# A change to a kernel

A Trainium2 kernel in Tile for eight cores. Each change is traced through the code before it is run; then its result is given, and at the end why.

## The inputs

From the reference program:

~~~python
kernel_name = 'mk_adaln_d1_jaxref_r8_dc4506'
_drawn_inputs = setup_float32
def setup_float32(seed: int=0):
    np.random.seed(seed)
    _w = jnp.asarray
    def _L0_attn_setup():
        import jax, jax.numpy as jnp
        import numpy as np
        HEADS = 16
        KV_HEADS = 4
        DIM_HEAD = 128
        DIM = 256
        ROPE_BASE = 10000.0
        def rotate_half(t):
            t1, t2 = jnp.split(t, 2, axis=-1)
            return jnp.concatenate((-t2, t1), axis=-1)
        def apply_rotary(t, cos, sin):
            return t * cos + rotate_half(t) * sin
        key = jax.random.key(0)
        ks = jax.random.split(key, 6)
        b, n = (4, 128)
        s = 1.0 / np.sqrt(DIM)
        x = jax.random.normal(ks[0], (b, n, DIM), dtype=jnp.float32)
        Wq = jax.random.normal(ks[1], (DIM, HEADS * DIM_HEAD), dtype=jnp.float32) * s
        Wk = jax.random.normal(ks[2], (DIM, KV_HEADS * DIM_HEAD), dtype=jnp.float32) * s
        Wv = jax.random.normal(ks[3], (DIM, KV_HEADS * DIM_HEAD), dtype=jnp.float32) * s
        Wo = jax.random.normal(ks[4], (HEADS * DIM_HEAD, DIM), dtype=jnp.float32) * s
        head_scale = 1.0 + 0.02 * jax.random.normal(ks[5], (1, HEADS, 1, 1), dtype=jnp.float32)
        return {'x': x, 'Wq': Wq, 'Wk': Wk, 'Wv': Wv, 'Wo': Wo, 'head_scale': head_scale}
    _L0_attn_in = _L0_attn_setup()
    def _L0_ffn_setup():
        import jax, jax.numpy as jnp
        import numpy as np
        TOP_K = 4
        key = jax.random.key(0)
        ks = jax.random.split(key, 5)
        H, I, E = (256, 96, 32)
        s = 0.02
        return {'hidden_states': jax.random.normal(ks[0], (1, 128, H), jnp.float32), 'router_w': jax.random.normal(ks[1], (E, H), jnp.float32) * s, 'gate_w': jax.random.normal(ks[2], (E, I, H), jnp.float32) * s, 'up_w': jax.random.normal(ks[3], (E, I, H), jnp.float32) * s, 'down_w': jax.random.normal(ks[4], (E, H, I), jnp.float32) * s}
    _L0_ffn_in = _L0_ffn_setup()
    _L0_c = _w((lambda *s: np.random.randn(*s).astype(np.float32) * 0.05)(4, 256))
    _L0_wmod = _w((lambda *s: np.random.randn(*s).astype(np.float32) * 0.05)(256, 6 * 256) * 256 ** (-0.5))
    _d = {'L0_attn_x': _L0_attn_in['x'], 'L0_attn_Wq': _L0_attn_in['Wq'], 'L0_attn_Wk': _L0_attn_in['Wk'], 'L0_attn_Wv': _L0_attn_in['Wv'], 'L0_attn_Wo': _L0_attn_in['Wo'], 'L0_attn_head_scale': _L0_attn_in['head_scale'], 'L0_ffn_router_w': _L0_ffn_in['router_w'], 'L0_ffn_gate_w': _L0_ffn_in['gate_w'], 'L0_ffn_up_w': _L0_ffn_in['up_w'], 'L0_ffn_down_w': _L0_ffn_in['down_w'], 'L0_c': _L0_c, 'L0_wmod': _L0_wmod}
    _x0 = _d['L0_attn_x']
    _d['L0_attn_x'] = jax.random.normal(jax.random.fold_in(jax.random.key(0), 1), (4, 1024, 256), dtype=_x0.dtype)
    del _x0
    return _d
def setup_float32(seed=0):
    import zlib
    import numpy as np
    out = dict(_drawn_inputs(seed))
    spreads = {}
    factors = {'L0_attn_head_scale': 8.0,
     'L0_ffn_router_w': 8.0,
     'L0_ffn_gate_w': 8.0,
     'L0_ffn_up_w': 8.0,
     'L0_ffn_down_w': 8.0}
    for name, (base, spread) in spreads.items():
        noise = np.random.default_rng([zlib.crc32(name.encode()), seed]).standard_normal(out[name].shape)
        drawn = base * np.exp(spread * noise) if base else spread * noise
        out[name] = jnp.asarray(drawn.astype(out[name].dtype))
    for name, factor in factors.items():
        out[name] = (out[name] * factor).astype(out[name].dtype)
    return out
def setup_inputs():
    return {k: jnp.asarray(v).astype(jnp.bfloat16) for k, v in setup_float32(0).items()}
~~~

## The kernel

This version passes the check below.

~~~python
import numpy as np
import ml_dtypes
import concourse.bass as bass
import concourse.tile as tile
from concourse import mybir
BF = mybir.dt.bfloat16
F32 = mybir.dt.float32
FH = mybir.dt.float16
ACTF = mybir.ActivationFunctionType
OP = mybir.AluOpType
GROUPS = [list(range(8))]
CORES = ("core_a", "core_b", "hbm")
def input_shard_spec():
    return {
        "L0_attn_x": (("core_a", "core_b"), None, None),
        "L0_c": (("core_a", "core_b"), None),
        "L0_ffn_gate_w": (CORES, None, None),
        "L0_ffn_up_w": (CORES, None, None),
        "L0_ffn_down_w": (CORES, None, None),
    }
def _consts():
    ident = np.eye(128, dtype=np.float32)
    k = np.arange(128)[:, None]
    q = np.arange(128)[None, :]
    tri = (k <= q).astype(np.float32)
    masks = np.stack([np.ones((128, 128), np.float32), tri, np.zeros((128, 128), np.float32)], axis=1)
    inv = 1.0 / 10000.0 ** (np.arange(0, 128, 2, dtype=np.float32) / 128.0)
    fr = np.arange(1024, dtype=np.float32)[None, :] * inv[:, None].astype(np.float32)
    cos = np.concatenate([np.cos(fr), np.cos(fr)], 0)
    sin = np.concatenate([np.sin(fr), -np.sin(fr)], 0)
    small = np.concatenate([ident, masks.reshape(128, 384)], 1)
    table = np.concatenate([ident, cos, sin], 1)
    return small.astype(ml_dtypes.bfloat16), table.astype(np.float16)
def kernel(tc, ins, outs):
    nc = tc.nc
    out = outs[0]
    x, c = ins["L0_attn_x"], ins["L0_c"]
    Wq, Wk, Wv, Wo = (ins["L0_attn_" + n] for n in ("Wq", "Wk", "Wv", "Wo"))
    hs, rw = ins["L0_attn_head_scale"], ins["L0_ffn_router_w"]
    gw, uw, dw, wmod = ins["L0_ffn_gate_w"], ins["L0_ffn_up_w"], ins["L0_ffn_down_w"], ins["L0_wmod"]
    V, S, P, T = nc.vector, nc.scalar, nc.gpsimd, nc.tensor
    small_np, table_np = _consts()
    small_d = nc.inline_tensor(small_np, name="small_consts")
    table_d = nc.inline_tensor(table_np, name="rope_table")
    half = V.partition_id() % 2
    from contextlib import ExitStack
    with ExitStack() as st:
        con = st.enter_context(tc.sbuf_pool(name="con", bufs=1))
        wk = st.enter_context(tc.sbuf_pool(name="wk", bufs=3))
        ps = st.enter_context(tc.psum_pool(name="ps", bufs=3))
        dr = st.enter_context(tc.tile_pool(name="dr", bufs=1, space=bass.MemoryType.DRAM))
        mhalf = con.tile([128, 8], F32, name="mhalf")
        P.memset(mhalf[:], -0.5)
        warm = con.tile([128, 1], F32, name="warm")
        P.memset(warm[:], 1.0)
        P.tensor_tensor(warm[:], warm[:], mhalf[:, 0:1], OP.pow)
        dum = con.tile([128, 1], F32, name="dum")
        S.activation(dum[:], mhalf[:, 0:1], ACTF.Tanh)
        xs = con.tile([128, 8, 256], BF, name="xs")
        xv = x[0].rearrange("(t p) f -> p t f", p=128)
        tab0 = con.tile([128, 2176], FH, name="tab0")
        ident = tab0[:, 0:128]
        tab = tab0[:, 128:2176].rearrange("p (a n) -> p a n", a=2)
        cT = con.tile([128, 2], BF, name="cT")
        setup = con.tile([128, 6144], BF, name="setup", tag="D")
        wm = setup[:, 0:3072].rearrange("p (k n) -> p k n", k=2)
        wmv = wmod[:, :].rearrange("(k p) n -> p k n", p=128)
        wks = con.tile([128, 2, 512], BF, name="wks")
        wqs = con.tile([128, 2, 2048], BF, name="wqs", tag="A")
        wqv = Wq[:, :].rearrange("(k p) n -> p k n", p=128)
        wvs = con.tile([128, 2, 512], BF, name="wvs")
        sm = con.tile([128, 512], BF, name="sm")
        identb = sm[:, 0:128]
        ld = nc.sync.dma_start
        ld(out=xs[:, 0:4], in_=xv[:, 0:4])
        ld(out=cT[:], in_=c[0].rearrange("(k p) -> p k", p=128), allow_slow_non_contiguous=True)
        ld(out=xs[:, 4:8], in_=xv[:, 4:8])
        ld(out=wm[:, :, 0:512], in_=wmv[:, :, 0:512])
        ld(out=tab0[:, 0:128], in_=table_d[:, 0:128])
        ld(out=wks[:], in_=Wk[:, :].rearrange("(k p) n -> p k n", p=128))
        ld(out=wqs[:, :, 0:512], in_=wqv[:, :, 0:512])
        ld(out=tab0[:, 128:2176], in_=table_d[:, 128:2176])
        ld(out=wvs[:], in_=Wv[:, :].rearrange("(k p) n -> p k n", p=128))
        ld(out=sm[:], in_=small_d[:, :])
        ld(out=wqs[:, :, 512:1024], in_=wqv[:, :, 512:1024])
        ld(out=wqs[:, :, 1024:2048], in_=wqv[:, :, 1024:2048])
        ld(out=wm[:, :, 512:1536], in_=wmv[:, :, 512:1536])
        gn = setup[:, 3072:3840].rearrange("p (t h) -> p t h", t=3)
        ld(out=gn, in_=gw[:, :, :].rearrange("e i h -> (e i) h").rearrange("(t p) h -> p t h", p=128))
        un = setup[:, 3840:4608].rearrange("p (t h) -> p t h", t=3)
        ld(out=un, in_=uw[:, :, :].rearrange("e i h -> (e i) h").rearrange("(t p) h -> p t h", p=128))
        dn = setup[:, 4608:5376].rearrange("p (k e i) -> p k e i", k=2, e=4)
        for k in range(2):
            ld(out=dn[:, k], in_=dw[:, k * 128:(k + 1) * 128, :].rearrange("e p i -> p e i"))
        wos = con.tile([128, 16, 256], BF, name="wos")
        ld(out=wos[:], in_=Wo[:, :].rearrange("(h p) n -> p h n", p=128))
        hsb = con.tile([128, 16], BF, name="hsb")
        ld(out=hsb[:], in_=hs[0].rearrange("h a b -> (a b) h").broadcast_to([128, 16]))
        rn = con.tile([32, 256], BF, name="rn")
        ld(out=rn[:], in_=rw[:, :])
        def ptile(shape, dt, tag):
            return ps.tile(shape, dt, tag=tag, name=tag, bufs={"s": 3, "po": 2, "m": 2, "y": 1}[tag])
        mv = con.tile([128, 8, 2], F32, name="mv")
        rstd = con.tile([128, 8], F32, name="rstd")
        ve = con.tile([128, 8], F32, name="ve")
        xn = con.tile([128, 8, 256], FH, name="xn", tag="E")
        def emit_ln(t0):
            for t in range(t0, t0 + 4):
                s6 = wk.tile([128, 6], F32, name="s6", bufs=4)
                V.bn_stats(s6[:], xs[:, t])
                V.bn_aggr(mv[:, t], s6[:])
            sl = slice(t0, t0 + 4)
            V.tensor_scalar(ve[:, sl], mv[:, sl, 1], 1e-5, None, OP.add)
            P.tensor_tensor(rstd[:, sl], ve[:, sl], mhalf[:, sl], OP.pow)
        def emit_xn(t0):
            for t in range(t0, t0 + 4):
                last = V.tensor_scalar(xn[:, t], xs[:, t], mv[:, t, 0:1], rstd[:, t:t + 1], OP.subtract, OP.mult)
            return last
        emit_ln(0)
        cf = con.tile([128, 2], F32, name="cf")
        S.activation(cf[:], cT[:], ACTF.Tanh, scale=0.5)
        sc0 = con.tile([128, 2], F32, name="sc0")
        V.scalar_tensor_tensor(sc0[:], cf[:], 1.0, cT[:], OP.add, OP.mult)
        scb = con.tile([128, 2], BF, name="scb")
        V.tensor_scalar(scb[:], sc0[:], 0.5, None, OP.mult)
        mods = con.tile([128, 4, 2], F32, name="mods")
        c1a = con.tile([128, 2, 2], F32, name="c1a")
        def emit_mod(a0):
            pm = ptile([128, 4], F32, "m")
            for a in range(2):
                off = (0, 256, 768, 1024)[a0 + a]
                for m in range(2):
                    for k in range(2):
                        T.matmul(pm[:, a * 2 + m:a * 2 + m + 1], wm[:, k, off + m * 128:off + (m + 1) * 128], scb[:, k:k + 1], start=(k == 0), stop=(k == 1))
            V.tensor_copy(mods[:, a0:a0 + 2].rearrange("p a b -> p (a b)"), pm[:])
            V.tensor_scalar(c1a[:, a0 // 2], mods[:, a0 + 1], 1.0, None, OP.add)
        gates = con.tile([128, 2, 256], F32, name="gates")
        def emit_gates():
            scB = con.tile([128, 2, 128], BF, name="scB")
            V.tensor_copy(scB[:], scb[:].unsqueeze(2).broadcast_to([128, 2, 128]))
            for a, off in enumerate((512, 1280)):
                pg = ptile([128, 256], F32, "m")
                for k in range(2):
                    T.matmul(pg[:], scB[:, k], wm[:, k, off:off + 256], start=(k == 0), stop=(k == 1))
                sg = wk.tile([128, 256], F32, name="sg", tag="f32t")
                V.tensor_scalar(sg[:], pg[:], 0.0, 2.0, OP.is_ge, OP.mult)
                mg = wk.tile([128, 256], F32, name="mg", tag="f32t")
                V.tensor_scalar(sg[:], sg[:], -1.0, None, OP.add)
                V.tensor_tensor(mg[:], pg[:], sg[:], OP.mult)
                V.scalar_tensor_tensor(gates[:, a], mg[:], 0.25, sg[:], OP.max, OP.mult)
        hT = con.tile([128, 2, 1024], FH, name="hT")
        def emit_hT(hf):
            for k in range(2):
                pt = ptile([128, 4, 128], FH, "m")
                for i in range(4):
                    T.transpose(pt[:, i], xn[:, hf * 4 + i, k * 128:(k + 1) * 128], ident)
                if k == 0:
                    S.activation(hT[:, k, hf * 512:(hf + 1) * 512], pt[:].rearrange("p a b -> p (a b)"), ACTF.Identity, bias=mods[:, 0, k:k + 1], scale=c1a[:, 0, k:k + 1])
                else:
                    V.tensor_scalar(hT[:, k, hf * 512:(hf + 1) * 512], pt[:].rearrange("p a b -> p (a b)"), c1a[:, 0, k:k + 1], mods[:, 0, k:k + 1], OP.mult, OP.add)
        emit_mod(0)
        emit_ln(4)
        emit_xn(0)
        emit_hT(0)
        lastx = emit_xn(4)
        emit_hT(1)
        hq = con.tile([128, 2, 512], FH, name="hq")
        for k in range(2):
            V.tensor_copy(hq[:, k].rearrange("p (j q) -> p j q", j=4), hT[:, k].rearrange("p (j h q) -> p j h q", j=4, h=2)[:, :, bass.ds(half, 1), :].rearrange("p j h q -> p j (h q)"))
        tabq = con.tile([128, 2, 512], FH, name="tabq")
        msk = con.tile([128, 2, 128], BF, name="msk")
        xq = con.tile([128, 4, 256], BF, name="xq")
        with tc.issue_after(lastx.ins):
            for k in range(2):
                V.tensor_copy(tabq[:, k].rearrange("p (j q) -> p j q", j=4), tab[:, k].rearrange("p (j h q) -> p j h q", j=4, h=2)[:, :, bass.ds(half, 1), :].rearrange("p j h q -> p j (h q)"))
            V.tensor_copy(msk[:], sm[:, 128:512].rearrange("p (a q) -> p a q", a=3)[:, bass.ds(1 - half, 2), :])
            V.tensor_copy(xq[:], xs[:].rearrange("p (j h) f -> p j h f", h=2)[:, :, bass.ds(half, 1), :].rearrange("p j h f -> p j (h f)"))
        V1 = con.tile([128, 8, 4, 129], BF, name="V1", tag="B")
        P.memset(V1[:, :, :, 128:129], 1.0)
        def emit_v(t):
            pv = ptile([128, 512], F32, "m")
            for k in range(2):
                T.matmul(pv[:], hT[:, k, t * 128:(t + 1) * 128], wvs[:, k], start=(k == 0), stop=(k == 1))
            S.copy(V1[:, t, :, 0:128], pv[:].rearrange("p (g d) -> p g d", g=4))
        def rope(dst, src_ps, cos, sin):
            qb = wk.tile([128, 512], FH, name="qb")
            S.copy(qb[:], src_ps[:])
            t1 = wk.tile([128, 512], FH, name="t1")
            t2 = wk.tile([128, 512], FH, name="t2")
            P.tensor_tensor(t1[:], qb[:], cos, OP.mult)
            V.tensor_tensor(t2[0:64], qb[64:128], sin[64:128], OP.mult)
            V.tensor_tensor(t2[64:128], qb[0:64], sin[0:64], OP.mult)
            V.tensor_tensor(dst, t1[:].rearrange("p (j q) -> p j q", j=4), t2[:].rearrange("p (j q) -> p j q", j=4), OP.add)
        kT = con.tile([128, 4, 1024], FH, name="kT")
        qT = con.tile([128, 4, 4, 4, 128], FH, name="qT", tag="C")
        def emit_k(g, hf):
            pk = ptile([128, 512], F32, "m")
            for k in range(2):
                T.matmul(pk[:], wks[:, k, g * 128:(g + 1) * 128], hT[:, k, hf * 512:(hf + 1) * 512], start=(k == 0), stop=(k == 1))
            rope(kT[:, g, hf * 512:(hf + 1) * 512].rearrange("p (j q) -> p j q", j=4), pk, tab[:, 0, hf * 512:(hf + 1) * 512], tab[:, 1, hf * 512:(hf + 1) * 512])
        def emit_q(g, r):
            h = g * 4 + r
            pq = ptile([128, 512], F32, "m")
            for k in range(2):
                T.matmul(pq[:], wqs[:, k, h * 128:(h + 1) * 128], hq[:, k], start=(k == 0), stop=(k == 1))
            rope(qT[:, g, :, r, :], pq, tabq[:, 0], tabq[:, 1])
        wloc = con.tile([128, 2304], BF, name="wloc", tag="F")
        WF = con.tile([128, 8, 2304], BF, name="WF")
        def emit_wprep():
            for a, src in enumerate((gn, un)):
                for k in range(2):
                    pt = ptile([128, 384], BF, "m")
                    for m in range(3):
                        T.transpose(pt[:, m * 128:(m + 1) * 128], src[:, m, k * 128:(k + 1) * 128], identb)
                    V.tensor_copy(wloc[:, a * 768 + k * 384:a * 768 + (k + 1) * 384], pt[:])
            for k in range(2):
                pt = ptile([128, 384], BF, "m")
                dv = dn[:, k].rearrange("p e i -> p (e i)")
                for m in range(3):
                    T.transpose(pt[:, m * 128:(m + 1) * 128], dv[:, m * 128:(m + 1) * 128], identb)
                V.tensor_copy(wloc[:, 1536:2304].rearrange("p (m n) -> p m n", m=3)[:, :, k * 128:(k + 1) * 128], pt[:].rearrange("p (m n) -> p m n", m=3))
            with tc.collective(replica_groups=GROUPS, shared_outs=[WF[:]], sems=1) as cc:
                (recv,) = cc.sems
                inc = cc.remote_dma_broadcast_einops(WF[:], wloc[:], remote_sem=recv, repeat="R p f -> S p R f")
                cc.wait_inc(recv, inc, acquire=[WF[:]])
        rT = con.tile([128, 2, 32], BF, name="rT")
        def emit_misc():
            pt = ptile([128, 2, 32], BF, "m")
            for k in range(2):
                T.transpose(pt[:, k], rn[:, k * 128:(k + 1) * 128], identb[0:32, 0:32])
            V.tensor_copy(rT[:], pt[:])
            for q in range(4):
                sl = slice(q * 4, q * 4 + 4)
                V.tensor_tensor(wos[:, sl], wos[:, sl], hsb[:, sl].unsqueeze(2).broadcast_to([128, 4, 256]), OP.mult)
        oTs = {}
        SCALE = float(1.0 / np.sqrt(128.0))
        rlb = con.tile([128, 64], F32, name="rlb")
        def emit_s(j, g):
            n = 2 * (j + 1)
            pT = wk.tile([128, 8, 512], BF, name="pT", bufs=2)
            for kt in [n - 2, n - 1] + list(range(n - 2)):
                s = ptile([128, 512], F32, "s")
                T.matmul(s[:], kT[:, g, kt * 128:(kt + 1) * 128], qT[:, g, j].rearrange("p r q -> p (r q)"), start=True, stop=True)
                S.activation(pT[:, kt], s[:], ACTF.Exp, scale=SCALE)
                if kt == n - 1:
                    pm_ = pT[:, n - 2:n].rearrange("p a (r q) -> p a r q", r=4)
                    (P if j >= 2 else V).tensor_tensor(pm_, pm_, msk[:].unsqueeze(2).broadcast_to([128, 2, 4, 128]), OP.mult)
            return pT
        def emit_pv(j, g, pT):
            n = 2 * (j + 1)
            if g == 0:
                oTs[j] = con.tile([128, 16, 128], FH, name="oT", bufs=3)
            on = wk.tile([128, 512], FH, name="on")
            for pr in range(2):
                po = ptile([128, 2, 129], F32, "po")
                for r in range(2):
                    rr = pr * 2 + r
                    for kt in range(n):
                        T.matmul(po[:, r], pT[:, kt, rr * 128:(rr + 1) * 128], V1[:, kt, g], start=(kt == 0), stop=(kt == n - 1))
                c0 = (j * 16) + g * 4 + pr * 2
                rl = rlb[:, c0:c0 + 2].unsqueeze(2)
                V.reciprocal(rl, po[:, :, 128:129])
                V.tensor_tensor(on[:, pr * 256:(pr + 1) * 256].rearrange("p (r d) -> p r d", r=2), po[:, :, 0:128], rl.broadcast_to([128, 2, 128]), OP.mult)
            pt = ptile([128, 4, 128], FH, "m")
            for r in range(4):
                T.transpose(pt[:, r], on[:, r * 128:(r + 1) * 128], ident)
            S.copy(oTs[j][:, g * 4:(g + 1) * 4, :], pt[:])
        x1 = con.tile([128, 4, 256], F32, name="x1")
        h2T = con.tile([128, 2, 4, 128], FH, name="h2T")
        wT = con.tile([32, 512], BF, name="wT")
        def emit_post(j):
            pw = ptile([128, 256], F32, "m")
            for h in range(16):
                T.matmul(pw[:], oTs[j][:, h], wos[:, h], start=(h == 0), stop=(h == 15))
            ta = wk.tile([128, 256], F32, name="ta", tag="f32t")
            V.tensor_tensor(ta[:], pw[:], gates[:, 0], OP.mult)
            V.tensor_tensor(x1[:, j], ta[:], xq[:, j], OP.add)
            s6 = wk.tile([128, 6], F32, name="s6b")
            V.bn_stats(s6[:], x1[:, j])
            m2 = wk.tile([128, 2], F32, name="m2")
            V.bn_aggr(m2[:], s6[:])
            ve2 = wk.tile([128, 1], F32, name="ve2")
            V.tensor_scalar(ve2[:], m2[:, 1:2], 1e-5, None, OP.add)
            rs2 = wk.tile([128, 1], F32, name="rs2")
            P.tensor_tensor(rs2[:], ve2[:], mhalf[:, 0:1], OP.pow)
            xn2 = wk.tile([128, 256], FH, name="xn2")
            V.tensor_scalar(xn2[:], x1[:, j], m2[:, 0:1], rs2[:], OP.subtract, OP.mult)
            for k in range(2):
                pt = ptile([128, 128], FH, "m")
                T.transpose(pt[:], xn2[:, k * 128:(k + 1) * 128], ident)
                S.activation(h2T[:, k, j], pt[:], ACTF.Identity, bias=mods[:, 2, k:k + 1], scale=c1a[:, 1, k:k + 1])
            pr = ptile([128, 32], F32, "m")
            for k in range(2):
                T.matmul(pr[:], h2T[:, k, j], rT[:, k], start=(k == 0), stop=(k == 1))
            lg = wk.tile([128, 32], F32, name="lg")
            V.tensor_copy(lg[:], pr[:])
            t8 = wk.tile([128, 8], F32, name="t8")
            V.max(t8[:], lg[:])
            nm = wk.tile([128, 1], F32, name="nm")
            V.tensor_scalar(nm[:], t8[:, 0:1], -1.0, None, OP.mult)
            V.memset(t8[:, 4:8], -3.0e38)
            rep = wk.tile([128, 32], F32, name="rep")
            V.match_replace(rep[:], t8[:], lg[:], 3.0e38)
            ex = wk.tile([128, 32], F32, name="ex")
            S.activation(ex[:], lg[:], ACTF.Exp, bias=nm[:])
            V.tensor_tensor(rep[:], rep[:], lg[:], OP.not_equal)
            em = wk.tile([128, 32], F32, name="em")
            sm4 = wk.tile([128, 1], F32, name="sm4")
            V.scalar_tensor_tensor(em[:], ex[:], 0.5, rep[:], OP.mult, OP.mult, accum_out=sm4[:])
            rsm = wk.tile([128, 1], F32, name="rsm")
            V.reciprocal(rsm[:], sm4[:])
            wtok = wk.tile([128, 32], BF, name="wtok")
            V.tensor_scalar(wtok[:], em[:], rsm[:], 0.5, OP.mult, OP.mult)
            pt = ptile([32, 128], BF, "m")
            T.transpose(pt[:], wtok[:], identb)
            V.tensor_copy(wT[:, j * 128:(j + 1) * 128], pt[:])
        GRP = ((0, 1), (2,), (3,))
        wB0 = None
        wBs, evs, obs, NT, Z, NI = [], [], [], [], [], []
        for sl in GRP:
            NT.append(128 * len(sl))
            Z.append(512 // NT[-1])
            NI.append(24 // Z[-1])
        def alloc_wb():
            a = con.tile([128, 24, 256], BF, name="wBa", tag="D")
            b = con.tile([128, 2, 24, 128], BF, name="wBb", tag="A")
            wBs.extend([a[:], b[:, 0], b[:, 1]])
        def emit_wb(u):
            nt = NT[u]
            t0 = GRP[u][0] * 128
            wd = dr.tile([32, nt], BF, name=f"wd{u}")
            nc.sync.dma_start(out=wd[:], in_=wT[:, t0:t0 + nt])
            wv = wBs[u].rearrange("p (a m) n -> p a m n", m=3)
            sv = wd[:].rearrange("(a e) n -> e a n", e=4)
            pieces = [(0, 0, 96, 0), (0, 96, 32, 1), (1, 0, 64, 1), (1, 64, 64, 2), (2, 0, 32, 2), (2, 32, 96, 3)]
            for i, (m, p0, np_, e) in enumerate(pieces):
                src = sv[e:e + 1].broadcast_to([np_, 8, nt])
                nc.sync.dma_start(out=wv[p0:p0 + np_, :, m, :], in_=src)
        for u in range(3):
            obs.append(con.tile([128, NT[u] // 128, 256], BF, name=f"ob{u}"))
        def emit_gu(u, i, GU=None):
            z_, nt = Z[u], NT[u]
            if GU is None:
                GU = ptile([128, z_, nt], F32, "s"), ptile([128, z_, nt], F32, "po")
            j0 = GRP[u][0]
            for dst, base in zip(GU, (0, 768)):
                for z in range(z_):
                    r, m = divmod(z_ * i + z, 3)
                    for k in range(2):
                        o = base + k * 384 + m * 128
                        T.matmul(dst[:, z], WF[:, r, o:o + 128], h2T[:, k, j0:j0 + nt // 128].rearrange("p j q -> p (j q)"), start=(k == 0), stop=(k == 1))
            return GU
        def emit_act(u, i, GU):
            z_, nt = Z[u], NT[u]
            G, U = GU
            th = wk.tile([128, z_, nt], BF, name="th")
            S.activation(th[:], G[:], ACTF.Tanh, scale=0.5)
            av = wk.tile([128, z_, nt], BF, name="av")
            V.scalar_tensor_tensor(av[:], th[:], 1.0, G[:], OP.add, OP.mult)
            uv = wk.tile([128, z_, nt], BF, name="uv")
            V.tensor_tensor(uv[:], U[:], av[:], OP.mult)
            hv = wk.tile([128, z_, nt], BF, name="hv")
            P.tensor_tensor(hv[:], uv[:], wBs[u][:, z_ * i:z_ * (i + 1)], OP.mult)
            return hv
        def emit_down(u, y, i, hv):
            z_ = Z[u]
            for z in range(z_):
                r, m = divmod(z_ * i + z, 3)
                for tt in range(NT[u] // 128):
                    T.matmul(y[:, tt], hv[:, z, tt * 128:(tt + 1) * 128], WF[:, r, 1536 + m * 256:1536 + (m + 1) * 256], start=(i == 0 and z == 0 and tt == 0), stop=(i == NI[u] - 1 and z == z_ - 1), skip_group_check=True)
        def emit_ffn(u, y, GU=None, end=lambda: None):
            if GU is None:
                GU = emit_gu(u, 0)
            hv = emit_act(u, 0, GU)
            for i in range(1, NI[u]):
                h2 = emit_act(u, i, emit_gu(u, i))
                emit_down(u, y, i - 1, hv)
                hv = h2
            end()
            emit_down(u, y, NI[u] - 1, hv)
        def new_y(u):
            return ptile([128, NT[u] // 128, 256], F32, "m" if u else "y")
        def emit_send(u, y):
            ob = obs[u]
            n = NT[u] // 128
            for tt in range(n):
                ty = wk.tile([128, 256], F32, name="ty", tag="f32t")
                V.tensor_tensor(ty[:], y[:, tt], gates[:, 1], OP.mult)
                V.tensor_tensor(ob[:, tt], ty[:], x1[:, GRP[u][0] + tt], OP.add)
            ev = evs[u]
            with tc.collective(replica_groups=GROUPS, shared_outs=[ev], sems=1) as cc:
                (recv,) = cc.sems
                inc = cc.remote_dma_broadcast_einops(ev, ob[:].rearrange("p a b -> p (a b)"), remote_sem=recv, repeat="R p f -> S p R f")
                cc.wait_inc(recv, inc, acquire=[ev])
            ov = out[:, :, :].rearrange("b (j h p) f -> p h b j f", j=4, h=2, p=128)
            evv = ev.rearrange("p (b h) (j f) -> p h b j f", h=2, j=n)
            for h in range(2):
                j0 = GRP[u][0]
                if n == 1:
                    (nc.sync, nc.scalar)[h].dma_start(out=ov[:, h, :, j0], in_=evv[:, h, :, 0])
                else:
                    for jj in range(n):
                        (nc.sync, nc.scalar)[h].dma_start(out=ov[:, h, :, j0 + jj], in_=evv[:, h, :, jj])
        def emit_check():
            ok = wk.tile([128, 64], F32, name="ok")
            cnt = wk.tile([128, 1], F32, name="cnt")
            V.tensor_scalar(ok[:], rlb[:], 1e20, None, OP.is_lt)
            V.scalar_tensor_tensor(ok[:], rlb[:], 1e-25, ok[:], OP.is_gt, OP.mult, accum_out=cnt[:])
            ones = wk.tile([128, 1], F32, name="ones")
            V.memset(ones[:], 1.0)
            pc = ptile([1, 1], F32, "m")
            T.matmul(pc[:], cnt[:], ones[:], start=True, stop=True)
            flag = con.tile([1, 1], mybir.dt.int32, name="flag")
            V.tensor_scalar(flag[:], pc[:], -1.0, 8192.0, OP.mult, OP.add)
            return nc.values_load(flag[0:1, 0:1], min_val=0, max_val=8192)
        def emit_exact():
            mq = wk.tile([128, 2, 128], F32, name="mq", bufs=1)
            for a in range(2):
                pt = ptile([128, 128], BF, "m")
                T.transpose(pt[:], msk[:, a], identb)
                V.tensor_scalar(mq[:, a], pt[:], -1.0, 1e30, OP.add, OP.mult)
            ss = con.tile([128, 1024], F32, name="ss", tag="E")
            pq = con.tile([128, 1024], BF, name="pq", tag="F")
            for j in range(4):
                n = 2 * (j + 1)
                for g in range(4):
                    pT = wk.tile([128, 8, 512], BF, name="pT", bufs=2)
                    for r in range(4):
                        for c0 in range(0, n, 4):
                            w = min(4, n - c0) * 128
                            s_ = ptile([128, 512], F32, "s")
                            T.matmul(s_[:, 0:w], qT[:, g, j, r], kT[:, g, c0 * 128:c0 * 128 + w], start=True, stop=True)
                            V.tensor_copy(ss[:, c0 * 128:c0 * 128 + w], s_[:, 0:w])
                        mt = ss[:, (n - 2) * 128:n * 128]
                        V.tensor_tensor(mt, mt, mq[:].rearrange("p a q -> p (a q)"), OP.add)
                        nm = wk.tile([128, 1], F32, name="nmx")
                        V.tensor_reduce(nm[:], ss[:, 0:n * 128], mybir.AxisListType.X, OP.max)
                        V.tensor_scalar(nm[:], nm[:], -SCALE, None, OP.mult)
                        S.activation(pq[:, 0:n * 128], ss[:, 0:n * 128], ACTF.Exp, bias=nm[:], scale=SCALE)
                        for c0 in range(0, n, 4):
                            w = min(4, n - c0)
                            pt = ptile([128, 4, 128], BF, "m")
                            for i in range(w):
                                T.transpose(pt[:, i], pq[:, (c0 + i) * 128:(c0 + i + 1) * 128], identb)
                            V.tensor_copy(pT[:, c0:c0 + w, r * 128:(r + 1) * 128], pt[:, 0:w])
                    emit_pv(j, g, pT)
                emit_post(j)
            emit_wb(0)
            emit_ffn(0, y0)
            emit_wb(1)
            emit_wb(2)
            emit_gu(1, 0, GU1)
        pend = []
        def flush():
            for a in pend:
                emit_pv(*a)
                if a[1] == 3:
                    emit_post(a[0])
            pend.clear()
        def att(j, g):
            pT = emit_s(j, g)
            flush()
            pend.append((j, g, pT))
        emit_k(0, 0)
        emit_q(0, 0)
        for r in range(1, 4):
            emit_q(0, r)
        for t in range(2):
            emit_v(t)
        emit_k(0, 1)
        for t in range(2, 6):
            emit_v(t)
        extra = {0: emit_wprep, 1: emit_gates, 2: lambda: (emit_mod(2), emit_misc()), 3: lambda: None}
        for g in range(4):
            att(0, g)
            if g < 3:
                emit_k(g + 1, 0)
                emit_q(g + 1, 0)
                emit_q(g + 1, 1)
            att(1, g)
            if g == 0:
                emit_v(6)
                emit_v(7)
            extra[g]()
            if g < 3:
                emit_q(g + 1, 2)
                emit_q(g + 1, 3)
            att(2, g)
            if g < 3:
                emit_k(g + 1, 1)
        att(3, 0)
        alloc_wb()
        emit_wb(0)
        for g in range(1, 4):
            att(3, g)
        flush()
        bad = emit_check()
        emit_wb(1)
        emit_wb(2)
        y0 = new_y(0)
        GU1 = []
        emit_ffn(0, y0, end=lambda: GU1.extend(emit_gu(1, 0)))
        with tc.If(bad != 0, preferred_fallthrough_block=False):
            emit_exact()
        ev0 = con.tile([128, 8, 512], BF, name="ev0", tag="B")
        ev1 = con.tile([128, 2, 8, 256], BF, name="ev1", tag="C")
        evs.extend([ev0[:], ev1[:, 0], ev1[:, 1]])
        y1, y2 = new_y(1), new_y(2)
        emit_send(0, y0)
        emit_ffn(1, y1, GU1)
        GU2 = emit_gu(2, 0)
        emit_send(1, y1)
        emit_ffn(2, y2, GU2)
        emit_send(2, y2)
~~~

## The check

Each version is built for the chip and then run in the instruction-level simulator with its race detector on. The run must end, and the outputs must be finite and agree with the reference within bounds. A version can fail by a data race, a semaphore race, a deadlock, NaN or inf, wrong values, a read of memory that it has not written, or a refusal by the build. The simulator fills memory that was never written with NaN and refuses most reads of bytes that still belong to an earlier tile. Tile gives a tile its slot at its first write; tiles of one tag take their slots in the order in which the code first writes them, while other ready work may be reordered; a deadlock over slots is found when the kernel is built.

## Change 1, to the kernel above

~~~diff
--- before.py
+++ after.py
@@ -192,7 +192,7 @@
             V.tensor_tensor(t2[64:128], qb[0:64], sin[0:64], OP.mult)
             V.tensor_tensor(dst, t1[:].rearrange("p (j q) -> p j q", j=4), t2[:].rearrange("p (j q) -> p j q", j=4), OP.add)
         kT = con.tile([128, 4, 1024], FH, name="kT")
-        qT = con.tile([128, 4, 4, 4, 128], FH, name="qT", tag="C")
+        qT = con.tile([128, 4, 16, 128], FH, name="qT", tag="C")
         def emit_k(g, hf):
             pk = ptile([128, 512], F32, "m")
             for k in range(2):
@@ -203,7 +203,7 @@
             pq = ptile([128, 512], F32, "m")
             for k in range(2):
                 T.matmul(pq[:], wqs[:, k, h * 128:(h + 1) * 128], hq[:, k], start=(k == 0), stop=(k == 1))
-            rope(qT[:, g, :, r, :], pq, tabq[:, 0], tabq[:, 1])
+            rope(qT[:, :, h, :], pq, tabq[:, 0], tabq[:, 1])
         wloc = con.tile([128, 2304], BF, name="wloc", tag="F")
         WF = con.tile([128, 8, 2304], BF, name="WF")
         def emit_wprep():
@@ -240,7 +240,7 @@
             pT = wk.tile([128, 8, 512], BF, name="pT", bufs=2)
             for kt in [n - 2, n - 1] + list(range(n - 2)):
                 s = ptile([128, 512], F32, "s")
-                T.matmul(s[:], kT[:, g, kt * 128:(kt + 1) * 128], qT[:, g, j].rearrange("p r q -> p (r q)"), start=True, stop=True)
+                T.matmul(s[:], kT[:, g, kt * 128:(kt + 1) * 128], qT[:, j, g * 4:(g + 1) * 4].rearrange("p r q -> p (r q)"), start=True, stop=True)
                 S.activation(pT[:, kt], s[:], ACTF.Exp, scale=SCALE)
                 if kt == n - 1:
                     pm_ = pT[:, n - 2:n].rearrange("p a (r q) -> p a r q", r=4)
@@ -265,18 +265,23 @@
             for r in range(4):
                 T.transpose(pt[:, r], on[:, r * 128:(r + 1) * 128], ident)
             S.copy(oTs[j][:, g * 4:(g + 1) * 4, :], pt[:])
-        x1 = con.tile([128, 4, 256], F32, name="x1")
-        h2T = con.tile([128, 2, 4, 128], FH, name="h2T")
+        x1 = con.tile([128, 1024], F32, name="x1")
+        h2T = con.tile([128, 2, 512], FH, name="h2T")
         wT = con.tile([32, 512], BF, name="wT")
-        def emit_post(j):
+        def emit_post(j, oT=None):
+            if oT is None:
+                oT = oTs[j]
+                at = lambda w: slice(j * w, (j + 1) * w)
+            else:
+                at = lambda w: bass.ds(j * w, w)
             pw = ptile([128, 256], F32, "m")
             for h in range(16):
-                T.matmul(pw[:], oTs[j][:, h], wos[:, h], start=(h == 0), stop=(h == 15))
+                T.matmul(pw[:], oT[:, h], wos[:, h], start=(h == 0), stop=(h == 15))
             ta = wk.tile([128, 256], F32, name="ta", tag="f32t")
             V.tensor_tensor(ta[:], pw[:], gates[:, 0], OP.mult)
-            V.tensor_tensor(x1[:, j], ta[:], xq[:, j], OP.add)
+            V.tensor_tensor(x1[:, at(256)], ta[:], xq[:].rearrange("p j f -> p (j f)")[:, at(256)], OP.add)
             s6 = wk.tile([128, 6], F32, name="s6b")
-            V.bn_stats(s6[:], x1[:, j])
+            V.bn_stats(s6[:], x1[:, at(256)])
             m2 = wk.tile([128, 2], F32, name="m2")
             V.bn_aggr(m2[:], s6[:])
             ve2 = wk.tile([128, 1], F32, name="ve2")
@@ -284,14 +289,14 @@
             rs2 = wk.tile([128, 1], F32, name="rs2")
             P.tensor_tensor(rs2[:], ve2[:], mhalf[:, 0:1], OP.pow)
             xn2 = wk.tile([128, 256], FH, name="xn2")
-            V.tensor_scalar(xn2[:], x1[:, j], m2[:, 0:1], rs2[:], OP.subtract, OP.mult)
+            V.tensor_scalar(xn2[:], x1[:, at(256)], m2[:, 0:1], rs2[:], OP.subtract, OP.mult)
             for k in range(2):
                 pt = ptile([128, 128], FH, "m")
                 T.transpose(pt[:], xn2[:, k * 128:(k + 1) * 128], ident)
-                S.activation(h2T[:, k, j], pt[:], ACTF.Identity, bias=mods[:, 2, k:k + 1], scale=c1a[:, 1, k:k + 1])
+                S.activation(h2T[:, k, at(128)], pt[:], ACTF.Identity, bias=mods[:, 2, k:k + 1], scale=c1a[:, 1, k:k + 1])
             pr = ptile([128, 32], F32, "m")
             for k in range(2):
-                T.matmul(pr[:], h2T[:, k, j], rT[:, k], start=(k == 0), stop=(k == 1))
+                T.matmul(pr[:], h2T[:, k, at(128)], rT[:, k], start=(k == 0), stop=(k == 1))
             lg = wk.tile([128, 32], F32, name="lg")
             V.tensor_copy(lg[:], pr[:])
             t8 = wk.tile([128, 8], F32, name="t8")
@@ -313,7 +318,7 @@
             V.tensor_scalar(wtok[:], em[:], rsm[:], 0.5, OP.mult, OP.mult)
             pt = ptile([32, 128], BF, "m")
             T.transpose(pt[:], wtok[:], identb)
-            V.tensor_copy(wT[:, j * 128:(j + 1) * 128], pt[:])
+            V.tensor_copy(wT[:, at(128)], pt[:])
         GRP = ((0, 1), (2,), (3,))
         wB0 = None
         wBs, evs, obs, NT, Z, NI = [], [], [], [], [], []
@@ -348,7 +353,7 @@
                     r, m = divmod(z_ * i + z, 3)
                     for k in range(2):
                         o = base + k * 384 + m * 128
-                        T.matmul(dst[:, z], WF[:, r, o:o + 128], h2T[:, k, j0:j0 + nt // 128].rearrange("p j q -> p (j q)"), start=(k == 0), stop=(k == 1))
+                        T.matmul(dst[:, z], WF[:, r, o:o + 128], h2T[:, k, j0 * 128:j0 * 128 + nt], start=(k == 0), stop=(k == 1))
             return GU
         def emit_act(u, i, GU):
             z_, nt = Z[u], NT[u]
@@ -386,7 +391,7 @@
             for tt in range(n):
                 ty = wk.tile([128, 256], F32, name="ty", tag="f32t")
                 V.tensor_tensor(ty[:], y[:, tt], gates[:, 1], OP.mult)
-                V.tensor_tensor(ob[:, tt], ty[:], x1[:, GRP[u][0] + tt], OP.add)
+                V.tensor_tensor(ob[:, tt], ty[:], x1[:, (GRP[u][0] + tt) * 256:(GRP[u][0] + tt + 1) * 256], OP.add)
             ev = evs[u]
             with tc.collective(replica_groups=GROUPS, shared_outs=[ev], sems=1) as cc:
                 (recv,) = cc.sems
@@ -414,41 +419,64 @@
             V.tensor_scalar(flag[:], pc[:], -1.0, 8192.0, OP.mult, OP.add)
             return nc.values_load(flag[0:1, 0:1], min_val=0, max_val=8192)
         def emit_exact():
-            mq = wk.tile([128, 2, 128], F32, name="mq", bufs=1)
-            for a in range(2):
-                pt = ptile([128, 128], BF, "m")
-                T.transpose(pt[:], msk[:, a], identb)
-                V.tensor_scalar(mq[:, a], pt[:], -1.0, 1e30, OP.add, OP.mult)
+            mbig = con.tile([128, 1920], BF, name="mbig", tag="F")
+            P.memset(mbig[:], 0.0)
+            P.affine_select(out=mbig[:], in_=mbig[:], pattern=[[-1, 1920]], compare_op=OP.is_ge, fill=-1e30, base=896, channel_multiplier=1)
             ss = con.tile([128, 1024], F32, name="ss", tag="E")
-            pq = con.tile([128, 1024], BF, name="pq", tag="F")
-            for j in range(4):
-                n = 2 * (j + 1)
-                for g in range(4):
-                    pT = wk.tile([128, 8, 512], BF, name="pT", bufs=2)
-                    for r in range(4):
-                        for c0 in range(0, n, 4):
-                            w = min(4, n - c0) * 128
-                            s_ = ptile([128, 512], F32, "s")
-                            T.matmul(s_[:, 0:w], qT[:, g, j, r], kT[:, g, c0 * 128:c0 * 128 + w], start=True, stop=True)
-                            V.tensor_copy(ss[:, c0 * 128:c0 * 128 + w], s_[:, 0:w])
-                        mt = ss[:, (n - 2) * 128:n * 128]
-                        V.tensor_tensor(mt, mt, mq[:].rearrange("p a q -> p (a q)"), OP.add)
-                        nm = wk.tile([128, 1], F32, name="nmx")
-                        V.tensor_reduce(nm[:], ss[:, 0:n * 128], mybir.AxisListType.X, OP.max)
-                        V.tensor_scalar(nm[:], nm[:], -SCALE, None, OP.mult)
-                        S.activation(pq[:, 0:n * 128], ss[:, 0:n * 128], ACTF.Exp, bias=nm[:], scale=SCALE)
-                        for c0 in range(0, n, 4):
-                            w = min(4, n - c0)
-                            pt = ptile([128, 4, 128], BF, "m")
-                            for i in range(w):
-                                T.transpose(pt[:, i], pq[:, (c0 + i) * 128:(c0 + i + 1) * 128], identb)
-                            V.tensor_copy(pT[:, c0:c0 + w, r * 128:(r + 1) * 128], pt[:, 0:w])
-                    emit_pv(j, g, pT)
-                emit_post(j)
-            emit_wb(0)
-            emit_ffn(0, y0)
-            emit_wb(1)
-            emit_wb(2)
+            oX = con.tile([128, 16, 128], FH, name="oT", bufs=3)
+            pX = wk.tile([128, 8, 512], BF, name="pT", bufs=2)
+            pq = pX[:, 0:2].rearrange("p a b -> p (a b)")
+            pTx = pX[:, 2:4].rearrange("p a (b q) -> p (a b) q", b=4)
+            with tc.For_i(0, 4, 1, hint_engines=()) as j:
+                with tc.For_i(0, 16, 1, hint_engines=()) as h:
+                    g = h // 4
+                    for c0 in range(2):
+                        s_ = ptile([128, 512], F32, "s")
+                        T.matmul(s_[:], qT[:].rearrange("p j h q -> p (j h q)")[:, bass.ds(j * 2048 + h * 128, 128)], kT[:].rearrange("p g n -> p (g n)")[:, bass.ds(g * 1024 + c0 * 512, 512)], start=True, stop=True)
+                        V.tensor_tensor(ss[:, c0 * 512:(c0 + 1) * 512], s_[:], mbig[:, bass.ds(896 + c0 * 512 - 256 * j - 128 * half, 512)], OP.add)
+                    nm = wk.tile([128, 1], F32, name="nmx")
+                    V.tensor_reduce(nm[:], ss[:], mybir.AxisListType.X, OP.max)
+                    V.tensor_scalar(nm[:], nm[:], -SCALE, None, OP.mult)
+                    S.activation(pq, ss[:], ACTF.Exp, bias=nm[:], scale=SCALE)
+                    for c0 in range(2):
+                        pt = ptile([128, 4, 128], BF, "m")
+                        for i in range(4):
+                            T.transpose(pt[:, i], pq[:, (c0 * 4 + i) * 128:(c0 * 4 + i + 1) * 128], identb)
+                        V.tensor_copy(pTx[:, c0 * 4:(c0 + 1) * 4], pt[:])
+                    po = ptile([128, 129], F32, "po")
+                    vv = V1[:].rearrange("p t g n -> p t (g n)")
+                    for kt in range(8):
+                        T.matmul(po[:], pTx[:, kt], vv[:, kt, bass.ds(g * 129, 129)], start=(kt == 0), stop=(kt == 7))
+                    rx = wk.tile([128, 1], F32, name="rx")
+                    V.reciprocal(rx[:], po[:, 128:129])
+                    ox = wk.tile([128, 128], FH, name="ox")
+                    V.tensor_scalar(ox[:], po[:, 0:128], rx[:], None, OP.mult)
+                    pt = ptile([128, 128], FH, "m")
+                    T.transpose(pt[:], ox[:], ident)
+                    S.copy(oX[:].rearrange("p h q -> p (h q)")[:, bass.ds(h * 128, 128)], pt[:])
+                emit_post(j, oX)
+            for u in range(3):
+                emit_wb(u)
+            zz = wk.tile([128, 128], BF, name="zz", bufs=1)
+            V.memset(zz[:], 0.0)
+            for tt in range(2):
+                T.matmul(y0[:, tt], zz[:], WF[:, 0, 0:256], start=(tt == 0), stop=False, skip_group_check=True)
+            wf = WF[:].rearrange("p r n -> p (r n)")
+            with tc.For_i(0, 8, 1, hint_engines=()) as r:
+                G, U = ptile([128, 256], F32, "s"), ptile([128, 256], F32, "m")
+                for m in range(3):
+                    for dst, base in ((G, 0), (U, 768)):
+                        for k in range(2):
+                            T.matmul(dst[:], wf[:, bass.ds(r * 2304 + base + k * 384 + m * 128, 128)], h2T[:, k, 0:256], start=(k == 0), stop=(k == 1))
+                    th = wk.tile([128, 256], BF, name="th")
+                    S.activation(th[:], G[:], ACTF.Tanh, scale=0.5)
+                    av = wk.tile([128, 256], BF, name="av")
+                    V.scalar_tensor_tensor(av[:], th[:], 1.0, G[:], OP.add, OP.mult)
+                    V.tensor_tensor(av[:], U[:], av[:], OP.mult)
+                    hv = wk.tile([128, 256], BF, name="hv")
+                    P.tensor_tensor(hv[:], av[:], wBs[0].rearrange("p a n -> p (a n)")[:, bass.ds(r * 768 + m * 256, 256)], OP.mult)
+                    for tt in range(2):
+                        T.matmul(y0[:, tt], hv[:, tt * 128:(tt + 1) * 128], wf[:, bass.ds(r * 2304 + 1536 + m * 256, 256)], start=False, stop=False, skip_group_check=True)
             emit_gu(1, 0, GU1)
         pend = []
         def flush():
~~~

### Trace

1. The diff in order.
 - `qT` goes from `[g, j, r, q]` to `[j, h, q]`, same bytes, tag "C". The `rope` destination and the `emit_s` operand follow.
 - `x1` and `h2T` are flattened. `emit_post(j, oT=None)` slices through `at`.
 - `emit_gu` and `emit_send` use flat slices.
 - `emit_exact` is rewritten. `mq` goes, and `pq` leaves tag "F". `mbig` (F), `oX` (tag oT), `pX` (tag pT), `zz`, `rx` and `ox` appear, with `For_i` loops over j, h and r. `y0` is zeroed by matmul and then accumulated.

2. `qT` on the main path. `emit_q(g, r)` sets `h = g * 4 + r` and writes `qT[:, :, h, :]`, shape [128,4,128], which matches `t1[:].rearrange("p (j q) -> p j q", j=4)`. For g=0, r=0 the offsets are 0, 2048, 4096 and 6144. `emit_s(0,0)` reads `qT[:, j, g * 4:(g + 1) * 4]`, elements 0..511, which are heads 0..3. For j=3, g=3 it reads 6144+1536=7680..8191, heads 12..15 of block 3. The columns still run (r q), as `pm_` splits them. All four `emit_q(g, ·)` precede `att(0, g)` in the code. Every byte read has a writer.

3. The static form of `emit_post`. For j=2, `at(256)` is 512:768 of `x1`, as `x1[:, 2]` was. `xq` flattens contiguously. `h2T[:, k, at(128)]` is 256:384. `emit_gu` for u=0 takes 0:256; for u=2, j0=3, it takes 384:512. `emit_send` for u=0, tt=1 takes 256:512, and for u=2 it takes 768:1024. The lambda closes over this call's `j`, so a later call cannot shift it.

4. Is the exact branch entered? `emit_check` is untouched: 128 × 64 = 8192 good values give `flag` = 0. q and k have entries near unit size, so scaled scores are of order 1 and the row sums are modest. `rl` lies well inside 1e-25..1e20. `tc.If(bad != 0, ...)` is expected to be skipped, but its body must still build.

5. The mask. `affine_select` keeps 0 where 896 + p − col ≥ 0 and fills −1e30 elsewhere. The slice starts at `896 + c0 * 512 - 256 * j - 128 * half`, so key k is kept when k ≤ 256j + 128·half + p, which is the token of the query row. The smallest start is 896−768−128=0, and the largest end is 896+512+512=1920, exactly the width. Both `half` and `j` are used here on VectorE, the engine on which `half` was made. −1e30 is finite in bf16, and after the max is subtracted the exponential is 0.

6. Inner loop bounds. The `qT` offset `j * 2048 + h * 128` at j=3, h=15 is 6144+1920, ending at 8192. `kT`: 3·1024+512+512=4096. At a middle trip h=6, g=1: `qT` column 768 and `kT` base 1024, the right group. `V1` at g·129, g=3, ends at 516 = 4·129. `pX[:, 0:2]` has 1024 columns for `pq`. `pX[:, 2:4]` splits to [128,8,128], disjoint from it. All eight kt blocks of `pTx` are written before the eight matmuls, and `V1` was written for t=0..7.

7. Operand rules. Scores are 512 fp32 columns, one bank. `V.tensor_tensor(ss..., s_, mbig...)` has a single PSUM input. The `P` instructions here touch only SBUF: `mbig`, and `av`, `wBs[0]` and `hv`. The transposes pair `pq` with `identb` (both bf16) and `ox` with `ident` (both fp16), with PSUM of the same dtype. Every moving offset lies on the free axis, none on partitions. All are element aligned.

8. Could PSUM slots run out inside the loops? `GU1` holds one "s" and one "po", and `y0` holds "y". That leaves two s, one po and two m. An h trip needs s twice in turn, one po, and m three times in turn; each tile is read out before the trip ends. `emit_post` takes m in sequence. The r loop holds one s and one m. No trip needs more than remains, and the final `emit_gu(1, 0, GU1)` rewrites tiles already owned.

9. SBUF slots. The order of tag oT is oTs[0..3], then `oX`. With three slots, `oX` takes the place of oTs[1], last read by `emit_post(1)`, issued by `flush()` before the branch. `pX` reuses a pT slot whose P·V reads were emitted before it. `mbig` is 1920·2 = 3840 bytes in F, where `wloc` needs 4608. `ss` equals `xn` at 4096. `mq` gives back 1024 bytes; `zz` and `ox` take 256 + 768, and `rx` a trifle. The growth is negligible.

10. `ss`, `pX` and `oX` are declared outside the loops but first written within them. Does a slot wait inside a repeated body jam? Their earlier holders' readers come before the branch, so such a wait depends on nothing later in the loop. The printed lines do not show how the builder places it; no cycle is visible.

11. `y0` zeroing. `start=(tt == 0)` clears the bank's bits, as the Trainium skill's PSUM page describes, and overwrites columns 0..255. The tt=1 matmul finds clear bits and overwrites 256..511. Both products are 0 × finite. Later matmuls with `start=False` add. `stop` is never true, but these calls carry `skip_group_check=True`, and the same page says the last flag has no effect.

12. The r loop. `wf` at r=7, m=2 ends at 16128+1536+768=18432, its size. The weight offset `base + k * 384 + m * 128` matches `emit_gu`. `wBs[0]` at r·768+m·256 is slice 3r+m, ending at 6144. At r=0 and m=0 it starts at 0, as `z_ * i + z` did.

13. Synchronisation. No hand-made semaphore is added, and the removed lines held none. By code order, `ev0` and `ev1` still follow the last reads of `V1` and `qT`. The collectives are unchanged.

14. Weighing. The main path changes only by equivalent layouts, and the skipped branch has consistent bounds and slots. The riskiest new access is the two-register `mbig` slice, closed by its 0..1920 range. What remains is builder acceptance of nested `For_i` in the `If` with many register offsets. The forecast is a pass.

Verdict before the run: it passes the check (chance of passing: 77 in 100).

### Result

The version passed the check.

## Why change 1 passed

A near version deadlocked:

~~~text
concourse.bass_interp.DeadlockException: Deadlock detected!
Tile s_2162 (needed by I-2155, BassTileLoopBlock from kernel.py::465) is waiting for a slot of tag 's' (without tag= or offset=, a tile's tag is its name) of pool 'ps' (bufs=3); only 1 of that tag's slots is held (by s_1983), but this control-flow block can't start until as many are free as its body uses.
If the tiles on a line above must be live at the same time, raise bufs= for their tag or give some of them another tag.
Core 0 deadlocked waiting for tile slot s_2162 (space=PSUM, bytes=262144, tag=Some("s_ps_103")) in instruction I-2155
~~~

From that version to this one:

~~~diff
--- before.py
+++ after.py
@@ -464,6 +464,6 @@
             wf = WF[:].rearrange("p r n -> p (r n)")
             with tc.For_i(0, 8, 1, hint_engines=()) as r:
+                G, U = ptile([128, 256], F32, "s"), ptile([128, 256], F32, "m")
                 for m in range(3):
-                    G, U = ptile([128, 256], F32, "s"), ptile([128, 256], F32, "m")
                     for dst, base in ((G, 0), (U, 768)):
                         for k in range(2):
~~~

The place most easily broken is PSUM tag "s" in the `r` loop of `emit_exact`. `ptile` gives "s" three slots. `GU1` is filled by `emit_gu(1, 0)` before the branch and used after it, so its first tile keeps one slot throughout; that is likely `s_1983`.

The rule comes from the near version's message: a control-flow block "can't start until as many are free as its body uses". There, `G, U = ptile([128, 256], F32, "s"), ptile([128, 256], F32, "m")` stood inside `for m in range(3):`. Python unrolls that loop, so the body used three "s" tiles with two slots free. The earlier `G` is finished before the next one is needed, but that does not help, because the block can't start until as many slots are free as its body uses.

In this version the line stands above the `m` loop. The body makes one "s" tile and one "m" tile, which `m` = 0, 1, 2 rewrite in turn. The `h` loop makes two "s" tiles, exactly the two left free. Its three "m" tiles against two slots did build; no tile of that tag was reported held, and the message does not say how a count above bufs is treated.

On a chip. No chip run of this version is shown, and a pass in the simulator leaves that open.

The trace in hindsight. Step 8 decided it: "That leaves two s" and "The r loop holds one s and one m" are the right counts. Its ground, "each tile is read out before the trip ends", is true but is not the builder's test. It would also have cleared the near version, whose three "s" tiles are used in turn. Step 14 named the `mbig` slice as the riskiest access; the near version broke on the slot count instead.

The pass settles the slot doubt of step 10 and the acceptance of nested `For_i` with register offsets in step 14. By step 4's argument `bad` is 0, so the arithmetic of the exact branch in steps 5, 6, 11 and 12 is likely not run.

To carry over. When straight-line code becomes a `For_i` body, take each PSUM tag that has a tile held across the loop, count every tile of it that one trip makes, unrolled Python loops included, and compare it with bufs less the tiles held; reuse in turn inside the body did not lower the count here.
